# Zero padding of the small stationary operands at start-up: engine placement and its synchronisation in the fused non-local and attention kernel

A Trainium2 kernel in raw Bass, reviewed for correctness before it was run.

## The reference

~~~python
import numpy as np
import jax
import jax.numpy as jnp
def _softmax(x, axis=-1):
    return jax.nn.softmax(x, axis=axis)
def _gelu(x):
    return jax.nn.gelu(x, approximate=True)
def _silu(x):
    return jax.nn.silu(x)
def _sigmoid(x):
    return jax.nn.sigmoid(x)
def _layernorm(x, axis=-1, eps=1e-05):
    m = jnp.mean(x, axis=axis, keepdims=True)
    v = jnp.var(x, axis=axis, keepdims=True)
    return (x - m) / jnp.sqrt(v + eps)
def _scatter_add(tgt, idx, src, axis=0):
    return tgt.at[idx].add(src)
def _segment_sum(src, seg, n):
    return jax.ops.segment_sum(src, seg, n)
kernel_name = 'mk_conv_seq_d2_conv_nchw256_r2_4aa511'
def setup_inputs(seed: int=0):
    np.random.seed(seed)
    _w = jnp.asarray
    def _rec_inputs():
        import jax
        import jax.numpy as jnp
        _gk = jax.random.key(seed)
        x = -0.0002928 + 1 * jax.random.normal(jax.random.fold_in(_gk, 1), (4, 128, 32, 32), jnp.float32)
        return x
    x = _rec_inputs()
    def _L0_conv_setup():
        import jax, jax.numpy as jnp
        import numpy as np
        IN_C = 128
        INTER_C = 64
        def _conv1x1(x_flat, w, b):
            return jnp.einsum('oc,bcn->bon', w, x_flat) + b[None, :, None]
        key = jax.random.key(seed)
        ks = jax.random.split(key, 9)
        x = jax.random.normal(ks[0], (4, IN_C, 32, 32), dtype=jnp.float32)
        s_in = 1.0 / np.sqrt(IN_C)
        s_mid = 1.0 / np.sqrt(INTER_C)
        return {'x': x, 'g_w': jax.random.uniform(ks[1], (INTER_C, IN_C), jnp.float32, -s_in, s_in), 'g_b': jax.random.uniform(ks[2], (INTER_C,), jnp.float32, -s_in, s_in), 'theta_w': jax.random.uniform(ks[3], (INTER_C, IN_C), jnp.float32, -s_in, s_in), 'theta_b': jax.random.uniform(ks[4], (INTER_C,), jnp.float32, -s_in, s_in), 'phi_w': jax.random.uniform(ks[5], (INTER_C, IN_C), jnp.float32, -s_in, s_in), 'phi_b': jax.random.uniform(ks[6], (INTER_C,), jnp.float32, -s_in, s_in), 'out_w': jax.random.uniform(ks[7], (IN_C, INTER_C), jnp.float32, -s_mid, s_mid), 'out_b': jax.random.uniform(ks[8], (IN_C,), jnp.float32, -s_mid, s_mid)}
    _L0_conv_all = _L0_conv_setup()
    _L0_conv_in = {k: v for k, v in _L0_conv_all.items() if k in ('g_w', 'g_b', 'theta_w', 'theta_b', 'phi_w', 'phi_b', 'out_w', 'out_b')}
    del _L0_conv_all
    def _L1_conv_setup():
        import jax, jax.numpy as jnp
        import numpy as np
        N, C, H, W = (4, 128, 32, 32)
        def conv1x1(x, w, b):
            return jnp.einsum('nchw,oc->nohw', x, w) + b[None, :, None, None]
        key = jax.random.key(seed)
        ks = jax.random.split(key, 4)
        scale = 1.0 / np.sqrt(C)
        return {'x': jax.random.normal(ks[0], (N, C, H, W), dtype=jnp.float32), 'theta_w': jax.random.normal(ks[1], (C, C), dtype=jnp.float32) * scale, 'theta_b': jnp.zeros((C,), dtype=jnp.float32), 'phi_w': jax.random.normal(ks[2], (C, C), dtype=jnp.float32) * scale, 'phi_b': jnp.zeros((C,), dtype=jnp.float32), 'conv1_w': jax.random.normal(ks[3], (C, C), dtype=jnp.float32) * scale, 'conv1_b': jnp.zeros((C,), dtype=jnp.float32)}
    _L1_conv_all = _L1_conv_setup()
    _L1_conv_in = {k: v for k, v in _L1_conv_all.items() if k in ('theta_w', 'theta_b', 'phi_w', 'phi_b', 'conv1_w', 'conv1_b')}
    del _L1_conv_all
    return {'x': x, 'L0_conv_g_w': _L0_conv_in['g_w'], 'L0_conv_g_b': _L0_conv_in['g_b'], 'L0_conv_theta_w': _L0_conv_in['theta_w'], 'L0_conv_theta_b': _L0_conv_in['theta_b'], 'L0_conv_phi_w': _L0_conv_in['phi_w'], 'L0_conv_phi_b': _L0_conv_in['phi_b'], 'L0_conv_out_w': _L0_conv_in['out_w'], 'L0_conv_out_b': _L0_conv_in['out_b'], 'L1_conv_theta_w': _L1_conv_in['theta_w'], 'L1_conv_theta_b': _L1_conv_in['theta_b'], 'L1_conv_phi_w': _L1_conv_in['phi_w'], 'L1_conv_phi_b': _L1_conv_in['phi_b'], 'L1_conv_conv1_w': _L1_conv_in['conv1_w'], 'L1_conv_conv1_b': _L1_conv_in['conv1_b']}
def reference(x, L0_conv_g_w, L0_conv_g_b, L0_conv_theta_w, L0_conv_theta_b, L0_conv_phi_w, L0_conv_phi_b, L0_conv_out_w, L0_conv_out_b, L1_conv_theta_w, L1_conv_theta_b, L1_conv_phi_w, L1_conv_phi_b, L1_conv_conv1_w, L1_conv_conv1_b):
    import jax
    import jax.numpy as jnp
    def _L0_conv_ref(x, g_w, g_b, theta_w, theta_b, phi_w, phi_b, out_w, out_b):
        import jax, jax.numpy as jnp
        import numpy as np
        IN_C = 128
        INTER_C = 64
        def _conv1x1(x_flat, w, b):
            return jnp.einsum('oc,bcn->bon', w, x_flat) + b[None, :, None]
        n, c, h, w = x.shape
        N = h * w
        x_flat = x.reshape(n, c, N)
        g_x = _conv1x1(x_flat, g_w, g_b).transpose(0, 2, 1)
        theta_x = _conv1x1(x_flat, theta_w, theta_b).transpose(0, 2, 1)
        phi_x = _conv1x1(x_flat, phi_w, phi_b)
        pairwise_weight = jnp.matmul(theta_x, phi_x) / N
        y = jnp.matmul(pairwise_weight, g_x)
        y = y.transpose(0, 2, 1)
        out = x_flat + _conv1x1(y, out_w, out_b)
        return out.reshape(n, c, h, w)
    def _L1_conv_ref(x, theta_w, theta_b, phi_w, phi_b, conv1_w, conv1_b):
        import jax, jax.numpy as jnp
        import numpy as np
        N, C, H, W = (4, 128, 32, 32)
        def conv1x1(x, w, b):
            return jnp.einsum('nchw,oc->nohw', x, w) + b[None, :, None, None]
        n, c, h, w = x.shape
        hw = h * w
        theta = conv1x1(x, theta_w, theta_b).reshape(n, c, hw)
        phi = conv1x1(x, phi_w, phi_b).reshape(n, c, hw)
        g = x.reshape(n, c, hw)
        scores = jnp.einsum('ncp,ncq->npq', theta, phi) / jnp.sqrt(jnp.asarray(c, x.dtype))
        attn = jax.nn.softmax(scores, axis=-1)
        f = jnp.einsum('npq,ncq->ncp', attn, g).reshape(n, c, h, w)
        result = conv1x1(f, conv1_w, conv1_b)
        return x + result
    def _gn(v, G=32, eps=1e-05):
        B_, C_, H_, W_ = v.shape
        g = v.reshape(B_, G, C_ // G, H_, W_)
        m = jnp.mean(g, axis=(2, 3, 4), keepdims=True)
        s = jnp.var(g, axis=(2, 3, 4), keepdims=True)
        return ((g - m) / jnp.sqrt(s + eps)).reshape(v.shape)
    def _ln_c(v, eps=1e-06):
        m = jnp.mean(v, axis=1, keepdims=True)
        s = jnp.var(v, axis=1, keepdims=True)
        return (v - m) / jnp.sqrt(s + eps)
    def _ln_t(v, eps=1e-05):
        m = jnp.mean(v, axis=-1, keepdims=True)
        s = jnp.var(v, axis=-1, keepdims=True)
        return (v - m) / jnp.sqrt(s + eps)
    def _to_tokens(v):
        B_, C_, H_, W_ = v.shape
        return v.reshape(B_, C_, H_ * W_).transpose(0, 2, 1)
    def _from_tokens(t, like):
        B_, C_, H_, W_ = like.shape
        return t.transpose(0, 2, 1).reshape(B_, C_, H_, W_)
    x = _L0_conv_ref(x, L0_conv_g_w, L0_conv_g_b, L0_conv_theta_w, L0_conv_theta_b, L0_conv_phi_w, L0_conv_phi_b, L0_conv_out_w, L0_conv_out_b)
    x = _L1_conv_ref(x, L1_conv_theta_w, L1_conv_theta_b, L1_conv_phi_w, L1_conv_phi_b, L1_conv_conv1_w, L1_conv_conv1_b)
    return x
_drawn_inputs = setup_inputs
def setup_inputs(seed=0):
    import zlib
    import numpy as np
    out = dict(_drawn_inputs(seed))
    spreads = {'L1_conv_theta_b': (0.0, 0.795),
     'L1_conv_phi_b': (0.0, 0.8),
     'L1_conv_conv1_b': (0.0, 0.1)}
    factors = {'L0_conv_g_b': 6.292, 'L0_conv_theta_b': 5.277, 'L0_conv_phi_b': 6.977}
    for name, (base, spread) in spreads.items():
        noise = np.random.default_rng([zlib.crc32(name.encode()), seed]).standard_normal(out[name].shape)
        drawn = base * np.exp(spread * noise) if base else spread * noise
        out[name] = jnp.asarray(drawn.astype(out[name].dtype))
    for name, factor in factors.items():
        out[name] = (out[name] * factor).astype(out[name].dtype)
    return out
~~~

## The kernel before

This version failed with a data race:

~~~text
RaceCondition: Serialization hazard (Pool instruction with Q7 core 4 writing SBUF partitions 64-79 then Pool instruction with Q7 core 0 writing SBUF partitions 64-79): the earlier instruction is Pool instruction #5 and engine Pool is only synchronized with Pool instructions through #4 when the current instruction issues; two Q7 cores both reading, or both writing, the same 16 SBUF partitions at the same time can corrupt data and hang the Pool engine (seen on trn2 hardware). Make the Pool engine wait for the earlier instruction's completion before it issues the current one.
Earlier instruction:
I-2055 :  PL Memset out=[dt.float32@identity_set:[[128, 128], [1, 128]]] mode=Const constant=0  update:S[identity_ready]++1
Current instruction:
I-2056 :  PL Memset out=[dt.float32@wi_set+16448:[[257, 64], [1, 257]]] mode=Const constant=0  update:S[wi_padded]++1
~~~

~~~python
from contextlib import ExitStack
import concourse.bass as bass
from concourse import mybir
F32 = mybir.dt.float32
F32R = mybir.dt.float32r
BF16 = mybir.dt.bfloat16
ALU = mybir.AluOpType
ACT = mybir.ActivationFunctionType
AX = mybir.AxisListType
IMAGES = 4
C = 128
CI = 64
PIX = 1024
TILE = 128
TILES = PIX // TILE
ALL = IMAGES * TILES
BANK = 512
HALVES = PIX // BANK
GROUPS = PIX // BANK
GT = TILES // GROUPS
ALL_GROUPS = IMAGES * GROUPS
PIECES = 4
CHUNKS_PER_PIECE = TILES // PIECES
CHUNKS_PER_HALF = TILES // HALVES
PIECES_PER_HALF = PIECES // HALVES
P_BUFFERS = 4
LAST_COLS = BANK - TILE
LAST_EARLY = 2
WARM_UP = 28
SCALE = float(C) ** -0.5
W_T, W_P, W_C = 0, C, 2 * C
W_B = 3 * C
B_T, B_P, B_C, B_O = 0, 1, 2, 3
I_T, I_O, I_TB = 0, C, 2 * C
I_COLS = 2 * C + 1
V_COLS = C + 2
V_PARTS = ((0, 3), (3, 6), (6, 8))
FIRST_T = (slice(0, TILE), slice(TILE, BANK), slice(BANK, PIX))
Z_BUFFERS = 3
JOBS = ("pg0", "pg1", "MT", "R", "A", "Z0", "Z1", "t0", "V0", "V1", "V2", "t1")
FIRST_JOBS = ("MT", "R", "A", "t1")
def aux_before(b, job):
    return len(FIRST_JOBS) + (b - 1) * len(JOBS) + JOBS.index(job) if b else FIRST_JOBS.index(job)
def aux_after(b, job):
    return aux_before(b, job) + 1
SPLIT_JOBS = ("A", "t0", "V0", "V1", "V2", "t1")
FIRST_SPLIT = ("A", "t1")
def high_after(b, job):
    return (len(FIRST_SPLIT) + (b - 1) * len(SPLIT_JOBS) + SPLIT_JOBS.index(job) if b
            else FIRST_SPLIT.index(job)) + 1
def build(nc, x, pg_weights, pg_bias, inner, weights, out):
    with ExitStack() as ctx:
        def sb(name, shape, dt=F32):
            return ctx.enter_context(nc.sbuf_tensor(name, shape, dt))
        def sem(name):
            return ctx.enter_context(nc.semaphore(name))
        pg_w = sb("pg_w", [C, C])
        pg_b = sb("pg_b", [C, C])
        wi = sb("wi", [C, I_COLS])
        w = sb("w", [C, 2 * C])
        bias = sb("bias", [C, 4])
        VW = sb("VW", [C, V_COLS])
        TP = sb("TP", [C, 2 * C])
        U = sb("U", [C, C + 3])
        UT_hi, UT_lo = sb("UT_hi", [C, C], F32R), sb("UT_lo", [C, C], F32R)
        identity = sb("identity", [C, C])
        table = sb("table", [C, 1])
        idle = sb("idle", [C, C], BF16)
        X = sb("X", [C, 2, PIX])
        X_hi, X_lo = sb("X_hi", [C, PIX], F32R), sb("X_lo", [C, PIX], F32R)
        pgT = sb("pgT", [C, TILES, C])
        MT = sb("MT", [C, CI])
        R = sb("R", [C, C])
        AT_hi, AT_lo = sb("AT_hi", [C, C], F32R), sb("AT_lo", [C, C], F32R)
        d = sb("d", [C, 1])
        Z = sb("Z", [C, Z_BUFFERS, PIX])
        Z_hi, Z_lo = sb("Z_hi", [C, 2, PIX], F32R), sb("Z_lo", [C, 2, PIX], F32R)
        t_hi, t_lo = sb("t_hi", [C, 2, PIX], F32R), sb("t_lo", [C, 2, PIX], F32R)
        V_hi, V_lo = sb("V_hi", [C, 2, PIX], F32R), sb("V_lo", [C, 2, PIX], F32R)
        rho = sb("rho", [C, 2, TILES])
        negmax = sb("negmax", [C, TILES])
        shift = sb("shift", [C, TILES])
        den = sb("den", [C, TILES])
        rden = sb("rden", [C, TILES])
        P = sb("P", [C, P_BUFFERS, PIX])
        PT_hi = sb("PT_hi", [C, GROUPS, TILES, BANK], F32R)
        PT_lo = sb("PT_lo", [C, GROUPS, TILES, BANK], F32R)
        V_last = sb("V_last", [C, PIX])
        PT_last = sb("PT_last", [C, TILES, TILE])
        attended = sb("attended", [C, GROUPS, BANK])
        result = sb("result", [C, GROUPS, BANK])
        ring = ctx.enter_context(nc.psum_tensor("ring", [C, 2, PIX], F32))
        turned = ctx.enter_context(nc.psum_tensor("turned", [C, PIX], F32))
        numer = ctx.enter_context(nc.psum_tensor("numer", [C, BANK], F32))
        aux = ctx.enter_context(nc.psum_tensor("aux", [C, BANK], F32))
        T_w, P_w = TP[:, 0:C], TP[:, C:2 * C]
        u, r0 = U[:, C:C + 1], U[:, C + 2:C + 3]
        last_rows = aux[:, 0:LAST_COLS]
        last_tile = ring[:, 1, 0:TILE]
        pg_w_loaded, pg_b_loaded, wi_loaded = sem("pg_w_loaded"), sem("pg_b_loaded"), sem("wi_loaded")
        w_loaded, bias_loaded, conv_loaded = sem("w_loaded"), sem("bias_loaded"), sem("conv_loaded")
        first_loaded = [sem(f"first_loaded{h}") for h in range(HALVES)]
        x_loaded = [sem(f"x_loaded{b}") for b in range(IMAGES)]
        idle_ready, table_ready, identity_ready = sem("idle_ready"), sem("table_ready"), sem("identity_ready")
        wi_padded, pad_ready = sem("wi_padded"), sem("pad_ready")
        tp_ready, tp_copied = sem("tp_ready"), sem("tp_copied")
        u_ready, u_copied, u_hi, u_lo = sem("u_ready"), sem("u_copied"), sem("u_hi"), sem("u_lo")
        vw_ready = sem("vw_ready")
        aux_ready, aux_high, aux_free = sem("aux_ready"), sem("aux_high"), sem("aux_free")
        first_pg, first_pg_copied = sem("first_pg"), sem("first_pg_copied")
        first_x_hi, first_x_lo, x_hi, x_lo = (sem(n) for n in ("first_x_hi", "first_x_lo", "x_hi", "x_lo"))
        first_z, first_z_hi, first_z_lo = sem("first_z"), sem("first_z_hi"), sem("first_z_lo")
        first_z_ready, z_hi, z_lo = sem("first_z_ready"), sem("z_hi"), sem("z_lo")
        first_t, first_t_hi, first_t_lo = sem("first_t"), sem("first_t_hi"), sem("first_t_lo")
        first_v, first_v_hi, first_v_lo = sem("first_v"), sem("first_v_hi"), sem("first_v_lo")
        scores_ready, max_ready, shift_ready = sem("scores_ready"), sem("max_ready"), sem("shift_ready")
        probs_ready, rden_ready, probs_normed = sem("probs_ready"), sem("rden_ready"), sem("probs_normed")
        turned_ready, turned_hi, turned_lo = sem("turned_ready"), sem("turned_hi"), sem("turned_lo")
        pieces_done, numer_copied = sem("pieces_done"), sem("numer_copied")
        result_ready, last_ready = sem("result_ready"), sem("last_ready")
        stored = [sem(f"stored{g}") for g in range(GROUPS)]
        last_stored = sem("last_stored")
        v_joined, last_turned = sem("v_joined"), [sem(f"last_turned{h}") for h in range(HALVES)]
        block = ctx.enter_context(nc.Block())
        def columns(half):
            return slice(half * BANK, (half + 1) * BANK)
        def half_chunks(half):
            return slice(half * CHUNKS_PER_HALF, (half + 1) * CHUNKS_PER_HALF)
        def half_range(half):
            return range(half * CHUNKS_PER_HALF, (half + 1) * CHUNKS_PER_HALF)
        def first_t_bank(part):
            return turned[:, 0:TILE] if part == 0 else turned[:, BANK:BANK + BANK - TILE]
        def chunks_of(bank, part):
            first, last = V_PARTS[part]
            return bank[:, 0:(last - first) * V_COLS].rearrange("p (j c) -> p j c", c=V_COLS)
        @block.sync
        def _(sp):
            for half in range(HALVES):
                sp.dma_start(X[:, 0, columns(half)], x[0, :, columns(half)]).then_inc(first_loaded[half], 16)
            sp.dma_start(w[:, :], weights[:, 0:2 * C]).then_inc(w_loaded, 16)
            sp.dma_start(VW[:, 0:C], weights[:, W_C:W_C + C]).then_inc(conv_loaded, 16)
            sp.dma_start(X[:, 1, :], x[1]).then_inc(x_loaded[1], 16)
            def load(b):
                if b == 2:
                    sp.wait_ge(first_x_lo, HALVES)
                else:
                    sp.wait_ge(aux_free, aux_after(b - 2, "pg1"))
                    sp.wait_ge(x_lo, b - 2)
                sp.dma_start(X[:, b % 2, :], x[b]).then_inc(x_loaded[b], 16)
            def store(b, g):
                sp.wait_ge(result_ready, b * GROUPS + g + 1)
                sp.dma_start(out[b, :, columns(g)], result[:, g, :]).then_inc(stored[g], 16)
            load(2)
            for b in range(IMAGES):
                if b + 3 < IMAGES:
                    load(b + 3)
                store(b, 0)
                if b < IMAGES - 1:
                    store(b, 1)
            b, g = IMAGES - 1, GROUPS - 1
            for part, cols in enumerate((slice(0, LAST_COLS), slice(LAST_COLS, BANK))):
                sp.wait_ge(last_ready, part + 1)
                sp.dma_start(out[b, :, BANK + cols.start:BANK + cols.stop],
                             result[:, g, cols]).then_inc(last_stored, 16)
            sp.wait_ge(stored[0], IMAGES * 16)
            sp.wait_ge(stored[1], (IMAGES - 1) * 16)
            sp.wait_ge(last_stored, 2 * 16)
        @block.tensor
        def _(pe):
            def three(to, lefts, rights, cols, first=True, last=True):
                (left_hi, left_lo), (right_hi, right_lo) = lefts, rights
                nc.tensor.matmul(to, left_hi, right_hi[:, cols], start=first, stop=False)
                nc.tensor.matmul(to, left_lo, right_hi[:, cols], start=False, stop=False)
                return nc.tensor.matmul(to, left_hi, right_lo[:, cols], start=False, stop=last)
            def phi_g_chunks(b, bank, half):
                for n, j in enumerate(half_range(half)):
                    mm = nc.tensor.matmul(bank[:, n * C:(n + 1) * C], X[:, b % 2, j * TILE:(j + 1) * TILE],
                                          pg_w[:, :], start=True, stop=True)
                return mm
            def inner_chunks(chunks):
                for j in chunks:
                    mm = nc.tensor.matmul(aux[0:CI, 0:CI], pgT[:, j, CI:C], pgT[:, j, 0:CI],
                                          start=(j == 0), stop=(j == TILES - 1))
                return mm
            def job_pg(b, half):
                pe.wait_ge(aux_free, aux_before(b, f"pg{half}"))
                if half == 0:
                    pe.wait_ge(x_loaded[b], 16)
                phi_g_chunks(b, aux, half).then_inc(aux_ready, 1)
            def job_MT(b):
                pe.wait_ge(aux_free, aux_before(b, "MT"))
                inner_chunks(range(TILES)).then_inc(aux_ready, 1)
            def job_R(b):
                pe.wait_ge(aux_free, aux_before(b, "R"))
                nc.tensor.matmul(aux[0:CI, 0:C], MT[:, :], wi[:, I_O:I_O + C],
                                 start=True, stop=True).then_inc(aux_ready, 1)
            def job_A(b):
                pe.wait_ge(aux_free, aux_before(b, "A"))
                nc.tensor.matmul(aux[:, 0:C], wi[:, I_T:I_T + C], R[:, :], start=True, stop=False)
                nc.tensor.matmul(aux[:, 0:C], identity[:, :], identity[:, :], start=False, stop=True)
                nc.tensor.matmul(aux[:, C:C + 1], R[:, :], wi[:, I_TB:I_TB + 1],
                                 start=True, stop=True).then_inc(aux_ready, 1)
            def affine_half(bank, half):
                return three(bank, (AT_hi[:, :], AT_lo[:, :]), (X_hi[:, :], X_lo[:, :]), columns(half))
            def job_Z(b, half):
                pe.wait_ge(aux_free, aux_before(b, f"Z{half}"))
                if half == 0:
                    pe.wait_ge(x_lo, b)
                affine_half(aux[:, :], half).then_inc(aux_ready, 1)
            def queries(b, bank, cols):
                return three(bank, (UT_hi[:, :], UT_lo[:, :]), (Z_hi[:, b % 2, :], Z_lo[:, b % 2, :]), cols)
            def job_t(b, half):
                pe.wait_ge(aux_free, aux_before(b, f"t{half}"))
                if b:
                    pe.wait_ge(z_lo, (b - 1) * HALVES + half + 1)
                queries(b, aux[:, :], columns(half)).then_inc(aux_ready, 1)
            def value_chunks(b, bank, part):
                first, last = V_PARTS[part]
                for j in range(first, last):
                    at = (j - first) * V_COLS
                    mm = nc.tensor.matmul(bank[:, at:at + V_COLS], Z[:, b % Z_BUFFERS, j * TILE:(j + 1) * TILE],
                                          VW[:, :], start=True, stop=True)
                return mm
            def job_V(b, part):
                pe.wait_ge(aux_free, aux_before(b, f"V{part}"))
                value_chunks(b, aux, part).then_inc(aux_ready, 1)
            def scores_half(n, half):
                b, t = divmod(n, TILES)
                rows = slice(t * TILE, (t + 1) * TILE)
                return three(ring[:, n % 2, columns(half)], (t_hi[:, b % 2, rows], t_lo[:, b % 2, rows]),
                             (Z_hi[:, b % 2, :], Z_lo[:, b % 2, :]), columns(half))
            def scores(n):
                b, t = divmod(n, TILES)
                if b == 0:
                    pe.wait_ge(first_t_lo, 1 if t == 0 else 2)
                if t == GT or (b and t == 0):
                    pe.wait_ge(aux_free, aux_after(b, "t0" if t < GT else "t1"))
                if b and t == 0:
                    pe.wait_ge(z_lo, b * HALVES)
                if n >= 2:
                    pe.wait_ge(probs_ready, n - 1)
                for half in range(HALVES):
                    if n == 0:
                        pe.wait_ge(first_z_lo, half + 1)
                    mm = scores_half(n, half)
                mm.then_inc(scores_ready, 1)
            def turn(n, half):
                if half == 0:
                    pe.wait_ge(probs_normed, n + 1)
                if n >= 1:
                    pe.wait_ge(turned_lo, (n - 1) * HALVES + half + 1)
                for j in half_range(half):
                    mm = nc.tensor.transpose(turned[:, j * TILE:(j + 1) * TILE],
                                             P[:, n % P_BUFFERS, j * TILE:(j + 1) * TILE], identity[:, :])
                mm.then_inc(turned_ready, 1)
            def attend(group, i):
                b, g = divmod(group, GROUPS)
                if i == 0:
                    if g == 0:
                        if b == 0:
                            pe.wait_ge(first_v_lo, len(V_PARTS))
                        else:
                            pe.wait_ge(aux_free, aux_after(b, "V2"))
                    if group >= 1:
                        pe.wait_ge(numer_copied, group)
                if i % PIECES_PER_HALF == 0:
                    half = i // PIECES_PER_HALF
                    pe.wait_ge(turned_lo, (group * GT + GT - 1) * HALVES + half + 1)
                for j in range(i * CHUNKS_PER_PIECE, (i + 1) * CHUNKS_PER_PIECE):
                    chunk = slice(j * C, (j + 1) * C)
                    for n, (left, right) in enumerate(((V_hi, PT_hi), (V_hi, PT_lo), (V_lo, PT_hi))):
                        mm = nc.tensor.matmul(numer[:, :], left[:, b % 2, chunk], right[:, g, j, :],
                                              start=(j == 0 and n == 0), stop=(j == TILES - 1 and n == 2))
                mm.then_inc(pieces_done, 1)
            def attend_last(j):
                b, rows, chunk = IMAGES - 1, slice(0, LAST_COLS), slice(j * C, (j + 1) * C)
                for n, (left, right) in enumerate(((V_hi, PT_hi), (V_hi, PT_lo), (V_lo, PT_hi))):
                    mm = nc.tensor.matmul(last_rows, left[:, b % 2, chunk], right[:, GROUPS - 1, j, rows],
                                          start=(j == 0 and n == 0), stop=(j == TILES - 1 and n == 2))
                return mm
            pe.wait_ge(idle_ready, 1)
            for _ in range(WARM_UP):
                nc.tensor.matmul(aux[:, 0:C], idle[:, :], idle[:, :], start=True, stop=True)
            pe.wait_ge(pg_w_loaded, 16)
            for half in range(HALVES):
                pe.wait_ge(first_loaded[half], 16)
                phi_g_chunks(0, ring[:, 0, columns(half)], half).then_inc(first_pg, 1)
            for half in range(HALVES):
                pe.wait_ge(first_pg_copied, half + 1)
                mm = inner_chunks(half_range(half))
            mm.then_inc(aux_ready, 1)
            pe.wait_ge(identity_ready, 2)
            pe.wait_ge(w_loaded, 16)
            nc.tensor.transpose(turned[:, 0:C], w[:, W_T:W_T + C], identity[:, :])
            nc.tensor.transpose(turned[:, C:2 * C], w[:, W_P:W_P + C], identity[:, :]).then_inc(tp_ready, 1)
            pe.wait_ge(pad_ready, 2)
            pe.wait_ge(wi_padded, 1)
            pe.wait_ge(wi_loaded, 16)
            job_R(0)
            pe.wait_ge(tp_copied, 1)
            pe.wait_ge(bias_loaded, 16)
            theta_b, phi_b = bias[:, B_T:B_T + 1], bias[:, B_P:B_P + 1]
            UT_bank = turned[:, BANK:BANK + C + 3]
            nc.tensor.matmul(UT_bank[:, 0:C], T_w, P_w, start=True, stop=True)
            nc.tensor.matmul(UT_bank[:, C:C + 1], P_w, theta_b, start=True, stop=True)
            nc.tensor.matmul(UT_bank[:, C + 1:C + 2], T_w, phi_b, start=True, stop=True)
            nc.tensor.matmul(UT_bank[:, C + 2:C + 3], theta_b.broadcast_to([C, C]), phi_b,
                             start=True, stop=True).then_inc(u_ready, 1)
            job_A(0)
            pe.wait_ge(aux_free, aux_after(0, "A"))
            for half in range(HALVES):
                pe.wait_ge(first_x_lo, half + 1)
                affine_half(ring[:, 1, columns(half)], half).then_inc(first_z, 1)
            pe.wait_ge(u_lo, 1)
            pe.wait_ge(first_z_lo, 1)
            queries(0, first_t_bank(0), FIRST_T[0]).then_inc(first_t, 1)
            pe.wait_ge(first_z_ready, 1)
            pe.wait_ge(vw_ready, 2)
            pe.wait_ge(conv_loaded, 16)
            value_chunks(0, numer, 0).then_inc(first_v, 1)
            scores(0)
            queries(0, first_t_bank(1), FIRST_T[1]).then_inc(first_t, 1)
            job_t(0, 1)
            pe.wait_ge(first_z_ready, 2)
            scores(1)
            for part in (1, 2):
                pe.wait_ge(first_v_lo, part)
                value_chunks(0, numer, part).then_inc(first_v, 1)
            def job_one(b, t):
                if t == 0:
                    job_pg(b, 0)
                if t == 1:
                    job_MT(b)
                if t == 2:
                    job_A(b)
                if t == 3:
                    job_Z(b, 1)
                if t == 4:
                    job_V(b, 0)
                if t == 5:
                    job_V(b, 2)
            def job_two(b, t):
                if t == 0:
                    job_pg(b, 1)
                if t == 1:
                    job_R(b)
                if t == 2:
                    job_Z(b, 0)
                if t == 3:
                    job_t(b, 0)
                if t == 4:
                    job_V(b, 1)
                if t == 5:
                    job_t(b, 1)
            for n in range(ALL - 1):
                b, t = divmod(n, TILES)
                if n + 2 < ALL:
                    scores(n + 2)
                turn(n, 0)
                if b + 1 < IMAGES:
                    job_one(b + 1, t)
                if n >= GT:
                    attend(n // GT - 1, n % GT)
                turn(n, 1)
                if b + 1 < IMAGES:
                    job_two(b + 1, t)
            attend(ALL_GROUPS - 2, PIECES - 1)
            pe.wait_ge(turned_lo, (ALL - 1) * HALVES)
            for j in range(LAST_EARLY):
                attend_last(j)
            for half in range(HALVES):
                turn(ALL - 1, half)
            for j in range(LAST_EARLY, TILES):
                mm = attend_last(j)
            mm.then_inc(pieces_done, 1)
            pe.wait_ge(v_joined, 1)
            for half in range(HALVES):
                pe.wait_ge(last_turned[half], 1)
                for j in half_range(half):
                    mm = nc.tensor.matmul(last_tile, V_last[:, j * C:(j + 1) * C], PT_last[:, j, :],
                                          start=(j == 0), stop=(j == TILES - 1))
            mm.then_inc(pieces_done, 1)
        @block.scalar
        def _(act):
            act.dma_start(pg_w[:, :], pg_weights).then_inc(pg_w_loaded, 16)
            act.dma_start(pg_b[:, :], pg_bias.broadcast_to([C, C])).then_inc(pg_b_loaded, 16)
            act.dma_start(wi[0:CI, :], inner).then_inc(wi_loaded, 16)
            act.dma_start(bias[:, :], weights[:, W_B:W_B + 4]).then_inc(bias_loaded, 16)
            act.wait_ge(table_ready, 1)
            nc.scalar.activation(table[:, :], table[:, :], ACT.Exp)
            def copy_MT(b):
                act.wait_ge(aux_ready, aux_after(b, "MT"))
                nc.scalar.activation(MT[0:CI, :], aux[0:CI, 0:CI], ACT.Copy, scale=1.0 / PIX).then_inc(aux_free, 1)
            def copy_R(b):
                act.wait_ge(aux_ready, aux_after(b, "R"))
                nc.scalar.activation(R[0:CI, :], aux[0:CI, 0:C], ACT.Copy).then_inc(aux_free, 1)
            def high_A(b):
                act.wait_ge(aux_ready, aux_after(b, "A"))
                nc.scalar.activation(AT_hi[:, :], aux[:, 0:C], ACT.Copy).then_inc(aux_high, 1)
            def make_Z(b, half):
                if b >= Z_BUFFERS:
                    act.wait_ge(result_ready, (b - Z_BUFFERS + 1) * GROUPS)
                act.wait_ge(aux_ready, aux_after(b, f"Z{half}"))
                nc.scalar.activation(Z[:, b % Z_BUFFERS, columns(half)], aux[:, :], ACT.Identity,
                                     bias=d[:, :]).then_inc(aux_free, 1)
            def high_t(b, half):
                act.wait_ge(aux_ready, aux_after(b, f"t{half}"))
                nc.scalar.activation(t_hi[:, b % 2, columns(half)], aux[:, :], ACT.Identity,
                                     bias=u).then_inc(aux_high, 1)
            def high_values(b, bank, part, done):
                first, last = V_PARTS[part]
                nc.scalar.activation(V_hi[:, b % 2, first * C:last * C].rearrange("p (j c) -> p j c", c=C),
                                     chunks_of(bank, part)[:, :, 0:C], ACT.Copy).then_inc(done, 1)
            def high_V(b, part):
                if b >= 2:
                    act.wait_ge(pieces_done, (b - 1) * GROUPS * PIECES)
                act.wait_ge(aux_ready, aux_after(b, f"V{part}"))
                high_values(b, aux, part, aux_high)
            def exps(n):
                t = n % TILES
                if n >= P_BUFFERS:
                    act.wait_ge(turned_ready, (n - P_BUFFERS + 1) * HALVES)
                act.wait_ge(shift_ready, n + 1)
                nc.scalar.activation(P[:, n % P_BUFFERS, :], ring[:, n % 2, :], ACT.Exp, bias=shift[:, t:t + 1],
                                     accum_out=den[:, t:t + 1]).then_inc(probs_ready, 1)
            def high_turned(n, half):
                group, k = divmod(n, GT)
                if group >= GROUPS and k == 0 and half == 0:
                    act.wait_ge(pieces_done, (group - GROUPS + 1) * PIECES)
                act.wait_ge(turned_ready, n * HALVES + half + 1)
                nc.scalar.activation(PT_hi[:, group % GROUPS, half_chunks(half), k * TILE:(k + 1) * TILE],
                                     turned[:, columns(half)].rearrange("p (j r) -> p j r", j=CHUNKS_PER_HALF),
                                     ACT.Copy).then_inc(turned_hi, 1)
            def copy_numer(group):
                if group >= GROUPS:
                    act.wait_ge(result_ready, group - GROUPS + 1)
                else:
                    act.wait_ge(bias_loaded, 16)
                act.wait_ge(pieces_done, (group + 1) * PIECES)
                nc.scalar.activation(attended[:, group % GROUPS, :], numer[:, :], ACT.Identity,
                                     bias=bias[:, B_C:B_C + 1]).then_inc(numer_copied, 1)
            for half in range(HALVES):
                act.wait_ge(first_loaded[half], 16)
                nc.scalar.activation(X_hi[:, columns(half)], X[:, 0, columns(half)], ACT.Copy).then_inc(first_x_hi, 1)
            act.wait_ge(pad_ready, 2)
            copy_MT(0)
            act.wait_ge(tp_ready, 1)
            nc.scalar.activation(TP[:, :], turned[:, 0:2 * C], ACT.Copy).then_inc(tp_copied, 1)
            copy_R(0)
            act.wait_ge(u_ready, 1)
            nc.scalar.activation(U[:, :], turned[:, BANK:BANK + C + 3], ACT.Copy, scale=SCALE).then_inc(u_copied, 1)
            high_A(0)
            act.wait_ge(aux_free, aux_after(0, "A"))
            for half in range(HALVES):
                act.wait_ge(first_z, half + 1)
                nc.scalar.activation(Z_hi[:, 0, columns(half)], ring[:, 1, columns(half)], ACT.Identity,
                                     bias=d[:, :]).then_inc(first_z_hi, 1)
            def first_z_copy(half):
                nc.scalar.activation(Z[:, 0, columns(half)], ring[:, 1, columns(half)], ACT.Identity,
                                     bias=d[:, :]).then_inc(first_z_ready, 1)
            def first_t_high(part):
                act.wait_ge(first_t, part + 1)
                nc.scalar.activation(t_hi[:, 0, FIRST_T[part]], first_t_bank(part), ACT.Identity,
                                     bias=u).then_inc(first_t_hi, 1)
            def first_v_high(part):
                act.wait_ge(first_v, part + 1)
                high_values(0, numer, part, first_v_hi)
            first_z_copy(0)
            act.wait_ge(u_copied, 1)
            first_t_high(0)
            first_z_copy(1)
            first_v_high(0)
            first_t_high(1)
            high_t(0, 1)
            exps(0)
            exps(1)
            first_v_high(1)
            first_v_high(2)
            def job_one(b, t):
                if t == 1:
                    copy_MT(b)
                if t == 2:
                    high_A(b)
                if t == 3:
                    make_Z(b, 1)
                if t == 4:
                    high_V(b, 0)
                if t == 5:
                    high_V(b, 2)
            def job_two(b, t):
                if t == 1:
                    copy_R(b)
                if t == 2:
                    make_Z(b, 0)
                if t == 3:
                    high_t(b, 0)
                if t == 4:
                    high_V(b, 1)
                if t == 5:
                    high_t(b, 1)
            for n in range(ALL - 1):
                b, t = divmod(n, TILES)
                high_turned(n, 0)
                if b + 1 < IMAGES:
                    job_one(b + 1, t)
                if n + 2 < ALL:
                    exps(n + 2)
                high_turned(n, 1)
                if n >= GT and n % GT == GT - 1:
                    copy_numer(n // GT - 1)
                if b + 1 < IMAGES:
                    job_two(b + 1, t)
            copy_numer(ALL_GROUPS - 2)
            act.wait_ge(turned_ready, (ALL - 1) * HALVES + 1)
            nc.scalar.activation(PT_last[:, half_chunks(0), :], turned[:, columns(0)].rearrange(
                "p (j r) -> p j r", j=CHUNKS_PER_HALF), ACT.Copy).then_inc(last_turned[0], 1)
        @block.vector
        def _(dve):
            nc.vector.memset(idle[:, :], 0.0).then_inc(idle_ready, 1)
            nc.vector.memset(table[:, :], 0.0).then_inc(table_ready, 1)
            def copy_pg(bank, half, done):
                nc.vector.tensor_tensor(pgT[:, half_chunks(half), :], bank.rearrange("p (j c) -> p j c", c=C),
                                        pg_b[:, :].rearrange("p (a c) -> p a c", a=1).broadcast_to(
                                            [C, CHUNKS_PER_HALF, C]), ALU.add).then_inc(done, 1)
            def make_pg(b, half):
                dve.wait_ge(aux_ready, aux_after(b, f"pg{half}"))
                copy_pg(aux[:, :], half, aux_free)
            def low_A(b):
                dve.wait_ge(aux_high, high_after(b, "A"))
                nc.vector.tensor_tensor(d[:, :], aux[:, C:C + 1], bias[:, B_O:B_O + 1], ALU.add)
                nc.vector.tensor_tensor(AT_lo[:, :], aux[:, 0:C], AT_hi[:, :].bitcast(F32),
                                        ALU.subtract).then_inc(aux_free, 1)
            def low_t(b, half):
                dve.wait_ge(aux_high, high_after(b, f"t{half}"))
                nc.vector.scalar_tensor_tensor(out=t_lo[:, b % 2, columns(half)], in0=aux[:, :], scalar=u,
                                               in1=t_hi[:, b % 2, columns(half)].bitcast(F32), op0=ALU.add,
                                               op1=ALU.subtract).then_inc(aux_free, 1)
            def low_values(b, bank, part, done):
                first, last = V_PARTS[part]
                nc.vector.tensor_scalar(rho[:, b % 2, first:last].rearrange("p (j c) -> p j c", c=1),
                                        chunks_of(bank, part)[:, :, C:C + 1], r0, None, ALU.add)
                nc.vector.tensor_tensor(V_lo[:, b % 2, first * C:last * C].rearrange("p (j c) -> p j c", c=C),
                                        chunks_of(bank, part)[:, :, 0:C],
                                        V_hi[:, b % 2, first * C:last * C].bitcast(F32).rearrange(
                                            "p (j c) -> p j c", c=C), ALU.subtract).then_inc(done, 1)
            def low_V(b, part):
                dve.wait_ge(aux_high, high_after(b, f"V{part}"))
                low_values(b, aux, part, aux_free)
            def row_max(n):
                b, t = divmod(n, TILES)
                dve.wait_ge(scores_ready, n + 1)
                nc.vector.tensor_reduce(negmax[:, t:t + 1], ring[:, n % 2, :], AX.X, ALU.max,
                                        negate=True).then_inc(max_ready, 1)
                if b == 0:
                    dve.wait_ge(first_v_lo, 1 if t < 3 else 2 if t < 6 else 3)
                else:
                    dve.wait_ge(aux_free, aux_after(b, "V2"))
                dve.wait_ge(max_ready, n + 1)
                nc.vector.tensor_scalar(shift[:, t:t + 1], negmax[:, t:t + 1], rho[:, b % 2, t:t + 1],
                                        rho[:, b % 2, t:t + 1], ALU.subtract, ALU.add).then_inc(shift_ready, 1)
            def norm(n):
                t = n % TILES
                dve.wait_ge(probs_ready, n + 1)
                nc.vector.reciprocal(rden[:, t:t + 1], den[:, t:t + 1]).then_inc(rden_ready, 1)
                dve.wait_ge(rden_ready, n + 1)
                nc.vector.tensor_scalar(P[:, n % P_BUFFERS, :], P[:, n % P_BUFFERS, :], rden[:, t:t + 1], None,
                                        ALU.mult).then_inc(probs_normed, 1)
            def low_turned(n, half):
                group, k = divmod(n, GT)
                rows = slice(k * TILE, (k + 1) * TILE)
                dve.wait_ge(turned_hi, n * HALVES + half + 1)
                nc.vector.tensor_tensor(PT_lo[:, group % GROUPS, half_chunks(half), rows],
                                        turned[:, columns(half)].rearrange("p (j r) -> p j r", j=CHUNKS_PER_HALF),
                                        PT_hi[:, group % GROUPS, half_chunks(half), rows].bitcast(F32),
                                        ALU.subtract).then_inc(turned_lo, 1)
            def finish_last(source, cols, count):
                g, b = GROUPS - 1, IMAGES - 1
                dve.wait_ge(pieces_done, (ALL_GROUPS - 1) * PIECES + count)
                nc.vector.scalar_tensor_tensor(out=result[:, g, cols], in0=source, scalar=bias[:, B_C:B_C + 1],
                                               in1=Z[:, b % Z_BUFFERS, g * BANK + cols.start:g * BANK + cols.stop],
                                               op0=ALU.add, op1=ALU.add).then_inc(last_ready, 1)
            dve.wait_ge(pg_b_loaded, 16)
            for half in range(HALVES):
                dve.wait_ge(first_pg, half + 1)
                copy_pg(ring[:, 0, columns(half)], half, first_pg_copied)
            for half in range(HALVES):
                dve.wait_ge(first_x_hi, half + 1)
                nc.vector.tensor_tensor(X_lo[:, columns(half)], X[:, 0, columns(half)],
                                        X_hi[:, columns(half)].bitcast(F32), ALU.subtract).then_inc(first_x_lo, 1)
            dve.wait_ge(bias_loaded, 16)
            low_A(0)
            dve.wait_ge(u_copied, 1)
            nc.vector.tensor_copy(UT_hi[:, :], U[:, 0:C]).then_inc(u_hi, 1)
            dve.wait_ge(u_hi, 1)
            nc.vector.tensor_tensor(UT_lo[:, :], U[:, 0:C], UT_hi[:, :].bitcast(F32), ALU.subtract).then_inc(u_lo, 1)
            dve.wait_ge(aux_free, aux_after(0, "A"))
            def first_z_low(half):
                dve.wait_ge(first_z_hi, half + 1)
                nc.vector.scalar_tensor_tensor(out=Z_lo[:, 0, columns(half)], in0=ring[:, 1, columns(half)],
                                               scalar=d[:, :], in1=Z_hi[:, 0, columns(half)].bitcast(F32),
                                               op0=ALU.add, op1=ALU.subtract).then_inc(first_z_lo, 1)
            def first_t_low(part):
                dve.wait_ge(first_t_hi, part + 1)
                cols = FIRST_T[part]
                nc.vector.scalar_tensor_tensor(out=t_lo[:, 0, cols], in0=first_t_bank(part), scalar=u,
                                               in1=t_hi[:, 0, cols].bitcast(F32), op0=ALU.add,
                                               op1=ALU.subtract).then_inc(first_t_lo, 1)
            def first_v_low(part):
                dve.wait_ge(first_v_hi, part + 1)
                low_values(0, numer, part, first_v_lo)
            first_z_low(0)
            first_t_low(0)
            first_z_low(1)
            first_v_low(0)
            first_t_low(1)
            row_max(0)
            low_t(0, 1)
            row_max(1)
            norm(0)
            first_v_low(1)
            first_v_low(2)
            def job_one(b, t):
                if t == 0:
                    make_pg(b, 0)
                if t == 2:
                    low_A(b)
                if t == 4:
                    low_V(b, 0)
                if t == 5:
                    low_V(b, 2)
            def job_two(b, t):
                if t == 0:
                    make_pg(b, 1)
                if t == 3:
                    low_t(b, 0)
                if t == 4:
                    low_V(b, 1)
                if t == 5:
                    low_t(b, 1)
            for n in range(ALL - 1):
                b, t = divmod(n, TILES)
                if n + 2 < ALL:
                    row_max(n + 2)
                low_turned(n, 0)
                if b + 1 < IMAGES:
                    job_one(b + 1, t)
                norm(n + 1)
                low_turned(n, 1)
                if b + 1 < IMAGES:
                    job_two(b + 1, t)
            dve.wait_ge(turned_ready, ALL * HALVES)
            nc.vector.tensor_copy(PT_last[:, half_chunks(1), :], turned[:, columns(1)].rearrange(
                "p (j r) -> p j r", j=CHUNKS_PER_HALF)).then_inc(last_turned[1], 1)
            dve.wait_ge(stored[GROUPS - 1], (IMAGES - 1) * 16)
            finish_last(last_rows, slice(0, LAST_COLS), 1)
            finish_last(last_tile, slice(LAST_COLS, BANK), 2)
        @block.gpsimd
        def _(pool):
            nc.gpsimd.memset(identity[:, :], 0.0).then_inc(identity_ready, 1)
            nc.gpsimd.memset(wi[CI:C, :], 0.0).then_inc(wi_padded, 1)
            pool.wait_ge(identity_ready, 1)
            nc.gpsimd.affine_select(out=identity[:, :], in_=identity[:, :], compare_op=ALU.not_equal, fill=1.0,
                                    base=0, pattern=[[-1, C]], channel_multiplier=1).then_inc(identity_ready, 1)
            nc.gpsimd.memset(MT[CI:C, :], 0.0).then_inc(pad_ready, 1)
            nc.gpsimd.memset(R[CI:C, :], 0.0).then_inc(pad_ready, 1)
            nc.gpsimd.memset(VW[:, C + 1:C + 2], 0.0).then_inc(vw_ready, 1)
            pool.wait_ge(u_copied, 1)
            nc.gpsimd.tensor_copy(VW[:, C:C + 1], U[:, C + 1:C + 2]).then_inc(vw_ready, 1)
            def split_x(b):
                pool.wait_ge(x_loaded[b], 16)
                if b == 1:
                    pool.wait_ge(first_z, HALVES)
                else:
                    pool.wait_ge(aux_free, aux_after(b - 1, "Z1"))
                nc.gpsimd.tensor_copy(X_hi[:, :], X[:, b % 2, :]).then_inc(x_hi, 1)
                pool.wait_ge(x_hi, b)
                nc.gpsimd.tensor_tensor(X_lo[:, :], X[:, b % 2, :], X_hi[:, :].bitcast(F32),
                                        ALU.subtract).then_inc(x_lo, 1)
            def split_z(b, half):
                count = (b - 1) * HALVES + half + 1
                cols = columns(half)
                pool.wait_ge(aux_free, aux_after(b, f"Z{half}"))
                nc.gpsimd.tensor_copy(Z_hi[:, b % 2, cols], Z[:, b % Z_BUFFERS, cols]).then_inc(z_hi, 1)
                pool.wait_ge(z_hi, count)
                nc.gpsimd.tensor_tensor(Z_lo[:, b % 2, cols], Z[:, b % Z_BUFFERS, cols],
                                        Z_hi[:, b % 2, cols].bitcast(F32), ALU.subtract).then_inc(z_lo, 1)
            def finish(group):
                b, g = divmod(group, GROUPS)
                pool.wait_ge(numer_copied, group + 1)
                if b >= 1:
                    pool.wait_ge(stored[g], b * 16)
                else:
                    pool.wait_ge(first_z_ready, g + 1)
                nc.gpsimd.tensor_tensor(result[:, g, :], attended[:, g, :], Z[:, b % Z_BUFFERS, columns(g)],
                                        ALU.add).then_inc(result_ready, 1)
            for i in range(IMAGES):
                if i >= 1:
                    finish((i - 1) * GROUPS)
                if i + 1 < IMAGES:
                    split_x(i + 1)
                    split_z(i + 1, 0)
                    split_z(i + 1, 1)
                else:
                    pool.wait_ge(aux_free, aux_after(i, "V2"))
                    nc.gpsimd.tensor_tensor(V_last[:, :], V_hi[:, i % 2, :].bitcast(F32),
                                            V_lo[:, i % 2, :].bitcast(F32), ALU.add).then_inc(v_joined, 1)
                if i >= 1:
                    finish((i - 1) * GROUPS + 1)
            finish((IMAGES - 1) * GROUPS)
def kernel(x, L0_conv_g_w, L0_conv_g_b, L0_conv_theta_w, L0_conv_theta_b, L0_conv_phi_w, L0_conv_phi_b,
           L0_conv_out_w, L0_conv_out_b, L1_conv_theta_w, L1_conv_theta_b, L1_conv_phi_w, L1_conv_phi_b,
           L1_conv_conv1_w, L1_conv_conv1_b):
    import numpy as np
    import concourse.bacc as bacc
    from concourse.bass_utils import run_bass_kernel_spmd
    n, c, h, wd = x.shape
    arrays = {
        "x_dram": np.ascontiguousarray(x.reshape(n, c, h * wd)),
        "pg_weights_dram": np.concatenate([L0_conv_phi_w.T, L0_conv_g_w.T], axis=1),
        "pg_bias_dram": np.concatenate([L0_conv_phi_b, L0_conv_g_b])[None, :],
        "inner_dram": np.concatenate([L0_conv_theta_w, L0_conv_out_w.T, L0_conv_theta_b[:, None]], axis=1),
        "weights_dram": np.concatenate(
            [L1_conv_theta_w.T, L1_conv_phi_w.T, L1_conv_conv1_w.T,
             L1_conv_theta_b[:, None], L1_conv_phi_b[:, None], L1_conv_conv1_b[:, None],
             L0_conv_out_b[:, None]], axis=1),
    }
    nc = bacc.Bacc("TRN2", target_bir_lowering=False, num_devices=1)
    args = [nc.dram_tensor(name, a.shape, mybir.dt.from_np(a.dtype), kind="ExternalInput").ap()
            for name, a in arrays.items()]
    args.append(nc.dram_tensor("out_dram", (n, c, h * wd), F32, kind="ExternalOutput").ap())
    build(nc, *args)
    r = run_bass_kernel_spmd(nc, [arrays], core_ids=[0])
    return r.results[0]["out_dram"].reshape(n, c, h, wd)
~~~

## The change

The kernel fuses a linear non-local block and a softmax attention block over four images, with hand-written semaphores on all five engines. The inner products have only 64 channels, so partitions 64–127 of `MT`, `R` and `wi` are zeroed once, and the following matmuls can then run on all 128 rows. This version issues those three fills on the Vector engine at the head of its stream. The Pool stream keeps only instructions that cover all 128 partitions from partition 0.

~~~diff
--- before.py
+++ after.py
@@ -517,8 +517,11 @@
         @block.vector
         def _(dve):
             nc.vector.memset(idle[:, :], 0.0).then_inc(idle_ready, 1)
             nc.vector.memset(table[:, :], 0.0).then_inc(table_ready, 1)
+            nc.vector.memset(MT[CI:C, :], 0.0).then_inc(pad_ready, 1)
+            nc.vector.memset(R[CI:C, :], 0.0).then_inc(pad_ready, 1)
+            nc.vector.memset(wi[CI:C, :], 0.0).then_inc(wi_padded, 1)
             def copy_pg(bank, half, done):
                 nc.vector.tensor_tensor(pgT[:, half_chunks(half), :], bank.rearrange("p (j c) -> p j c", c=C),
                                         pg_b[:, :].rearrange("p (a c) -> p a c", a=1).broadcast_to(
                                             [C, CHUNKS_PER_HALF, C]), ALU.add).then_inc(done, 1)
@@ -656,14 +659,11 @@
             finish_last(last_tile, slice(LAST_COLS, BANK), 2)
         @block.gpsimd
         def _(pool):
             nc.gpsimd.memset(identity[:, :], 0.0).then_inc(identity_ready, 1)
-            nc.gpsimd.memset(wi[CI:C, :], 0.0).then_inc(wi_padded, 1)
             pool.wait_ge(identity_ready, 1)
             nc.gpsimd.affine_select(out=identity[:, :], in_=identity[:, :], compare_op=ALU.not_equal, fill=1.0,
                                     base=0, pattern=[[-1, C]], channel_multiplier=1).then_inc(identity_ready, 1)
-            nc.gpsimd.memset(MT[CI:C, :], 0.0).then_inc(pad_ready, 1)
-            nc.gpsimd.memset(R[CI:C, :], 0.0).then_inc(pad_ready, 1)
             nc.gpsimd.memset(VW[:, C + 1:C + 2], 0.0).then_inc(vw_ready, 1)
             pool.wait_ge(u_copied, 1)
             nc.gpsimd.tensor_copy(VW[:, C:C + 1], U[:, C + 1:C + 2]).then_inc(vw_ready, 1)
             def split_x(b):
~~~

## The check

The check is the build for the chip, then a run in the instruction-level simulator with its race detector on. The run must end, and the outputs must be finite and agree with the reference within bounds. The ways it can end:

A. it passes
B. a data race: two accesses to the same memory (SBUF, PSUM or DRAM) that nothing orders, a PSUM bank conflict among them
C. a semaphore race: a wait that different increments can meet, or an increment or clear that is not ordered with a wait and can change what the wait sees
D. deadlock or hang: instructions wait on each other for ever, whether the build finds the cycle, the simulator stops, or the run times out
E. NaN or inf turns up in an output or on the way
F. wrong values: finite, but they differ from the reference by more than the check allows
G. a read of memory that was never written or still holds another tile's data, or an access out of bounds
H. the build refuses the kernel: no space, an operand or instruction that the hardware rules do not allow, or a check of the builder such as low-precision accumulation
I. the chip stops the program with an error

## The review, before the run

**The reported hazard.** Pool is left with `memset(identity)`, a wait, `affine_select`, `memset(VW[:, C + 1:C + 2])`, a wait, the `tensor_copy` into `VW[:, C:C + 1]`, and then the split, finish and join operations. Each covers 128 partitions from partition 0, so every Q7 core keeps its own 16 partitions. The `MT` and `R` fills also started at partition 64 and would have been the next offenders; they have moved too. Pool's own read-after-write pairs wait on `identity_ready`, `x_hi` and `z_hi`.

**The moved fills.**
- `pad_ready` gets two increments and `wi_padded` one, all from Vector. PE waits for 2 and 1 before `job_R(0)`; ACT waits for 2 before `copy_MT(0)`.
- The fills wait on nothing, so they add no cycle.
- ACT writes `MT[0:CI]` and `R[0:CI]`, and the DMA writes `wi[0:CI]`. All are disjoint from partitions 64–127, and the padding is never overwritten.
- A Vector memset from partition 64 has no inputs, so the two-quadrant hang rule does not apply.

**`aux` bank.** PE issues MT, R, A, t1 for image 0, then twelve jobs per image in `JOBS` order. Each job waits for `aux_before`. ACT and Vector both increment `aux_free`, but each increment depends on the previous one through PE. `aux_high` orders ACT's read before Vector's.

**Other PSUM.**
- `scores(n)` waits for `probs_ready` n-1 before reusing its ring slot.
- `turn(n)` waits for the previous `turned_lo`. Its first use is covered by `first_t_lo` reaching 2.
- `attend` waits for `numer_copied`.
- `last_rows` in `aux` is safe because `scores(28)` waited for t1 of image 3. `last_tile` is safe through `probs_normed` 32.
- No accumulation group is open when another `start=True` hits its bank.

**Buffer reuse.**
- `P` waits for `turned_ready` four tiles back.
- `PT_hi` waits for `pieces_done` (group-1)*4.
- `V_hi` waits for (b-1)*8 pieces.
- `Z` slot 0 is reused by image 3 after `result_ready` 2, with the PE readers finished earlier.
- `X` slot 0 is reloaded after `first_x_lo` 2; Vector had already waited for `first_pg` 2, so PE's reads are done.
- `result` waits for `stored[g]`, with at most one store in flight per `stored[g]` semaphore.

**Counts.** `pieces_done` is 28 after seven groups, then 29 and 30, matching `finish_last`. `result_ready` reaches 7. `turned_lo` reaches 62 before `attend_last`.

**Deadlock.** The prologue was followed across PE, ACT, Vector and Pool up to `scores(2)`. Later cross-iteration waits refer to earlier trips: `make_Z(3, 0)` at n=18 needs `finish(1)`, whose last inputs arrive at n=11.

**Numerics and reads.** The algebra gives (I+A)x+d, then T^T P with u. Terms constant along a softmax row cancel, and `shift` equals `negmax` up to rounding. The split products keep three terms. All 131 columns of `U` are written before they are copied.

**Least trusted place.** In the prologue, ACT's `first_z_copy(0)` reads `ring[:, 1, columns(0)]` with no wait. Vector's `first_z_low(0)` reads the same bank after only `first_z_hi` 1, and nothing orders the two. Half 1 is similar: after `first_t_high(0)` ACT reads 512 columns, while Vector needs only a 128-column `first_t_low(0)` before its own read.

Both are reads of settled data, so no value can change by the data-race rule. The Trainium skill's page "PSUM — Partial Sum Buffer" does count a ScalarE read beside a VectorE read of one bank and quadrant as a collision. If the detector applies that to read pairs, this stops the run. The pair is outside the edited lines, and the earlier failure came too soon to exercise it. The carefully arranged, hand-tuned prologue suggests, without proving, that this order has been run before.

Chances: A 0.59, B 0.33, C 0.01, D 0.02, E 0.005, F 0.02, G 0.01, H 0.01, I 0.005.
Forecast: A

## The result

The version failed with a data race.

~~~text
PsumBankConflict: PSUM bank conflict (core 0): DVE READ(ring) and the earlier Activation READ(ring) both use PSUM bank 2, partitions 0-31, and nothing orders them: the earlier instruction is Activation instruction #15 and engine DVE is only synchronized with Activation instructions through #13. Two engines may not access one 2048-byte PSUM bank within the same 32-partition quadrant at the same time, reads included and whether or not their bytes overlap (here partitions 0-127 on Activation and 0-127 on DVE): the bank is one single-ported RAM per partition and the hardware does not arbitrate. On trn2 the NEFF runs to completion and NRT reports TRAINIUM_NC_ERROR_TYPE_PSUM_COLLISION (NRT_EXEC_COMPLETED_WITH_ERR, code 1004), a colliding read can return corrupted data and a colliding Activation or DVE write is mostly dropped; measured for every pairing of a PE write, an Activation read or write and a DVE read or write in one block, clean across quadrants and across banks. Order the two with a semaphore wait, or put them on different banks. (neuron-cc's scheduler fences such pairs, in a pass concourse does not run; Tile serializes the accesses to each PSUM bank.)
Prior Instruction I-1205 : ACT Activation out=[dt.float32@Z_set:[[3072, 128], [1, 512]]] in=[dt.float32@ring_set+1024:[[2048, 128], [1, 512]], dt.float32@d_set:[[1, 128], [1, 1]], 1, 0] func=ActivationFunctionType.Identity  update:S[first_z_ready]++1
Current Instruction I-1559 : DVE TensorScalarPtr wait:S[first_z_hi]>=1 out=[dt.float32r@Z_lo_set:[[2048, 128], [1, 512]]] in=[dt.float32@ring_set+1024:[[2048, 128], [1, 512]], dt.float32@d_set:[[1, 128], [1, 1]], dt.float32@Z_hi_set:[[2048, 128], [1, 512]]] op0=AluOpType.add reverse0=False op1=AluOpType.subtract reverse1=False apply_transpose=False is_tensor_scalar_addr=False is_scalar_tensor_tensor=True is_tensor_tensor_scan=False negate_second_output=False  update:S[first_z_lo]++1
~~~

## The repair

A later version passed the same check. Against the failing version:

~~~diff
--- before.py
+++ after.py
@@ -456,6 +456,7 @@
                 nc.scalar.activation(Z_hi[:, 0, columns(half)], ring[:, 1, columns(half)], ACT.Identity,
                                      bias=d[:, :]).then_inc(first_z_hi, 1)
             def first_z_copy(half):
+                act.wait_ge(first_z_lo, half + 1)
                 nc.scalar.activation(Z[:, 0, columns(half)], ring[:, 1, columns(half)], ACT.Identity,
                                      bias=d[:, :]).then_inc(first_z_ready, 1)
             def first_t_high(part):
~~~

## Why

The fault lies between two reads of one PSUM bank in the start-up code for image 0. The edit did not touch either read.

`ring` is `[C, 2, PIX]` in fp32, which is 8 KiB per partition, or four banks. The message's `ring_set+1024` is element 1024, the first half of slot 1. That is bank 2, written by `affine_half(ring[:, 1, columns(half)], half)` with half 0.

Three instructions read this half:
- ACT makes the high part and signals it with `.then_inc(first_z_hi, 1)`.
- Vector computes the remainder in `first_z_low(0)`, after `dve.wait_ge(first_z_hi, half + 1)`.
- ACT reads the bank again in `first_z_copy(0)` to fill `Z`. In the failing version that function holds no wait.

The ACT stream agrees with the tool's numbers if the DMAs are counted and the waits are not. It holds four DMAs, the `table` Exp, two `X_hi` copies, `copy_MT`, `TP`, `copy_R`, `U` and `high_A`, which is twelve instructions. The two `Z_hi` activations are therefore #13 and #14, and `first_z_copy(0)` is #15.

Vector's wait for `first_z_hi` at 1 covers ACT through #13, exactly as reported. ACT #15 does not wait for this Vector read. It may run before, during or after `first_z_low(0)`. Both instructions span partitions 0-127 of bank 2, so they meet in every quadrant.

Half 1 has the same gap in bank 3. Counting on, `first_t_high(0)` is #16 and `first_z_copy(1)` is #17. Before `first_z_low(1)`, Vector has waited for `first_t_hi` at 1, which covers ACT only through #16. The tool stopped at half 0, so no run reported this second pair on its own.

The repair adds one line inside `first_z_copy`: `act.wait_ge(first_z_lo, half + 1)`. `first_z_lo` is raised by Vector's own read of that half, so ACT's second read starts only after it completes. The order on each half becomes ACT `Z_hi`, Vector `Z_lo`, ACT `Z`. Since the line sits in the function, it covers both halves. It is a real ordering and not a way round the checker.

The new wait closes no cycle. `first_z_low(0)` needs nothing from ACT later than `first_z_hi` at 1, which precedes `first_z_copy(0)` in ACT's stream. `first_z_low(1)` needs `first_t_low(0)` ahead of it, and that needs ACT's `first_t_high(0)`. ACT issues `first_t_high(0)` before `first_z_copy(1)`. The later run passed, so it also ended.

The change under review has nothing to do with this fault. Moving the `MT`, `R` and `wi` fills to Vector removed the Pool pair of the earlier message: that message is gone, and the passing version keeps the fills where they were moved. Both `first_z_copy` and `first_z_low` stand unchanged in the version before, whose report came at the Pool instruction right after #5.

The evidence does not settle whether the two reads would overlap in time on a given chip run. Nor does it show whether a wait for half 0 alone would have been reported at half 1; by the count above it should have been (not run).

## On a chip

It can, if the two reads overlap in time. The Trainium skill's page "PSUM — Partial Sum Buffer" reports that a ScalarE read beside a VectorE read of one bank and quadrant raises the collision error (status 1004) and mostly returns wrong data to the readers, so image 0's `Z` or `Z_lo` could be corrupted. How often they would overlap here was not run.

## The review in hindsight

The review named the cause and chose another letter. It pointed to `first_z_copy(0)` against `first_z_low(0)`, said "nothing orders the two", described half 1 correctly, and still forecast A with B at 0.33.

The first wrong step is "Both are reads of settled data, so no value can change by the data-race rule." It judged the pair by the ordinary rule for memory bytes, although the next sentence cites the PSUM rule that counts two reads as a collision. That same page says colliding reads mostly come back wrong. Case B also lists a PSUM bank conflict by name, so whether the checker treats read pairs this way deserved far more weight.

The second is "The carefully arranged, hand-tuned prologue suggests, without proving, that this order has been run before." Nothing printed supports that. The only earlier run printed was stopped at the Pool instruction right after #5, and the review itself noted that it "came too soon to exercise it".

The code and that PSUM rule were enough: bank 2 from the `ring` shape, `first_z_hi` at 1 covering ACT only through the first `Z_hi` activation, and no wait in `first_z_copy`. That suspicion was left open, with no line of code to close it.

Nothing printed contradicts the rest of the survey: the later version passed with one added wait, so the moved fills and the other orderings were clean under this check.

## What to carry to other kernels

In hand-synchronised code, list every TensorE, ScalarE and VectorE access to each PSUM bank and quadrant, reads included, and find the semaphore that orders each cross-engine pair. When one engine reads a bank, signals, and later reads it again, the signal does not cover the second read; check what orders that read against the other engine's access. After an early stop by the race detector is repaired, the code beyond that point was not tested by that run, so check it as if it were new.
